# A change to a kernel

A Trainium2 kernel in raw Bass. Each change is traced through the code before it is run; then its result is given, and at the end why.

## The kernel

This version passes the check below. Parts that the changes do not touch are left out, as marked.

~~~python
from contextlib import ExitStack
import concourse.bass as bass
from concourse import mybir
F32 = mybir.dt.float32
F32R = mybir.dt.float32r
U8 = mybir.dt.uint8
I32 = mybir.dt.int32
U32 = mybir.dt.uint32
ALU = mybir.AluOpType
ACT = mybir.ActivationFunctionType
AX = mybir.AxisListType
P = 128
# ... lines 13 to 16 left out
def lm_tower(nc, x, emb, attn_w, router_w, w1, b1, w2, b2, gamma, beta,
             W_in, conv_w, conv_b, A_log, dt_bias, Dskip, norm_w, W_out,
             tri_w1, tri_b1, tri_w2, tri_b2, out):
    B, T = x.shape
    V, D = emb.shape
    E, _, F = w1.shape
    FT = F // P
    CONV, _, TAPS = conv_w.shape
    H = A_log.shape[0]
    DI = norm_w.shape[0]
# ... lines 27 to 30 left out
    RR = B * V
    N2 = 2 * P
    NI = RR // N2
    NTILE = RR // P
    CH = T // P
    NCH = B * CH
    TOPK = 2
    NX = (TOPK * RR + E * (N2 - 1)) // N2
    NSL = 2 * NX
# ... lines 40 to 44 left out
    with ctx:
        def sb(name, shape, dt=F32):
            return ctx.enter_context(nc.sbuf_tensor(name, shape, dt))
        def sem(name):
            return ctx.enter_context(nc.semaphore(name))
        bank = [ctx.enter_context(nc.psum_tensor(f"bank{i}", [P, BANK], F32)) for i in range(8)]
        REGION = 16384 + 1920
        early = ExitStack()
        x_hi, x_lo = (early.enter_context(nc.sbuf_tensor(n, [P, 2, N2], F32R, side="right")) for n in ("x_hi", "x_lo"))
        up_w = early.enter_context(nc.sbuf_tensor("up_w", [P, 4, W12], F32R, side="right"))
        down_w = early.enter_context(nc.sbuf_tensor("down_w", [P, 4, W3], F32, side="right"))
        region = [early.enter_context(nc.sbuf_tensor("early", [P, REGION - 4 * N2 - 4 * (W12 + W3)], F32, side="right"))]
        xrow_r = up_w[:, :, 0:2 * D].rearrange("p q (j d) -> p q j d", j=2)
        place = [0]
        def phase():
            place[0] = 0
        def take(shape, dt=F32):
            size = 1
            for s in shape[1:]:
                size *= s
            view = region[0][0:shape[0], place[0]:place[0] + size]
            place[0] += size
            assert place[0] <= region[0].shape[1], place[0]
            if dt != F32:
                view = view.bitcast(dt)
            if len(shape) > 2:
                axes = "abcd"[:len(shape) - 1]
                view = view.rearrange(f"p ({' '.join(axes)}) -> p {' '.join(axes)}",
                                      **dict(zip(axes[1:], shape[2:])))
            return view
        ident = sb("ident", [P, P])
        upper = sb("upper", [P, P])
        later = sb("later", [P, P])
        later_r = ctx.enter_context(nc.sbuf_tensor("later_r", [P, P], F32R))
# ... lines 79 to 84 stand in the diff
        onehot = sb("onehot", [V, B, T], U8)
        hT = sb("hT", [P, RR])
        xT = sb("xT", [P, RR])
        arena = sb("arena", [P, NCH * P])
# ... lines 89 to 98 stand in the diff
        phase()
        emb_sb = take([V, D])
        attn_sb = take([D, D])
        router_sb = sb("router_sb", [D, E])
        b1_rows = take([E * FT, P])
        NZX = 2 * DI + 2 * NS
        win_rows = take([P, NZX // P, D])
        windt_rows = take([H, D])
# ... lines 107 to 117 left out
        normw_rows = take([DI // P, P])
        wout_rows = take([D, DI])
        wout_T = sb("wout_T", [P, DI // P, D])
        tri1_rows = take([P, P])
        tri2_rows = take([P, P])
# ... lines 123 to 126 left out
        counts = sb("counts", [V, B])
        rden = sb("rden", [V, B])
        lne = take([V, D])
        lneT = take([D, V])
        projT = take([D, V])
        tanh_s = take([V, V])
        expT = take([V, V])
# ... lines 134 to 154 stand in the diff
        row_id = take([P, NTILE])
        place[0] = kept
        mask, placed, prod = (take([P, NTILE, E]) for _ in range(3))
        total, cum, carry = (take([P, E, NTILE]) for _ in range(3))
        tiles_more = take([P, E, RR // N2])
        tiles_of = take([P, 4, E])
# ... lines 161 to 169 stand in the diff
        slot_row = sb("slot_row", [P, NSL], U32)
        tile_ei = sb("tile_ei", [P, NX], I32)
        xd = nc.dram_tensor("xd", [RR, D], F32, kind="Internal").ap()
        hd = nc.dram_tensor("hd", [RR, D], F32, kind="Internal").ap()
        sd = nc.dram_tensor("sd", [RR, 3 * D], F32, kind="Internal").ap()
        yd = nc.dram_tensor("yd", [NX * N2, D], F32, kind="Internal").ap()
# ... lines 176 to 186 left out
        place[0] = NTILE * D
# ... lines 188 to 195 left out
        def rounded(name, shape):
            return ctx.enter_context(nc.sbuf_tensor(name, shape, F32R, side="right"))
# ... lines 198 to 236 left out
        h3_bns = sb("h3_bns", [P, NCH, 6])
        TD = 4
        phase()
        NT = NCH // TD
        h3_s = take([P, 5, NCH])
        xn = take([P, 2, TD, D])
        xnT = take([P, 2, TD * P])
# ... lines 244 to 254 stand in the diff
        S = {n: sem(n) for n in names}
        class Chain:
            def __init__(self, eng, name):
                self.eng, self.sem, self.base, self.n = eng, S[name], 0, 0
            def start(self, base):
                self.base, self.n = base, 0
            def link(self, ins):
                self.n += 1
                ins.then_inc(self.sem, 1)
                self.eng.wait_ge(self.sem, self.base + self.n)
        def bc_rows(ap, n):
            return ap.unsqueeze(0).to_broadcast([n] + list(ap.shape))
        def turn(m, r, lag):
            return m + (r - lag) // 4
        def rolling(eng, step, count, body, depth, first=0):
            first = max(first, -(-depth // body))
            full = count // body
            for k in range(first * body):
                step(k // body, k % body, lambda lag: k >= lag)
            with eng.Fori(first, full) as m:
                for r in range(body):
                    step(m, r, lambda lag: True)
            for k in range(full * body, count + depth):
                step(k // body, k % body, lambda lag: k - lag < count)
        def wait_past(eng, name, value):
            if not (isinstance(value, int) and value <= 0):
                eng.wait_ge(S[name], value)
# ... lines 282 to 298 stand in the diff
                    (windt_rows[:, :], W_in[NZX:NZX + H, :]),
                    (wout_rows[:, :], W_out), (tri1_rows[:, :], tri_w1), (tri2_rows[:, :], tri_w2),
                    (normw_rows, norm_w.rearrange("(c p) -> c p", p=P)),
                    (tap_col[:, :, :], conv_w.rearrange("(c p) o k -> p c (o k)", p=P)),
                    (alog_bc[:, :], bc_rows(A_log, P)), (dtb_bc[:, :], bc_rows(dt_bias, V)),
                    (trib1_col[:, :], tri_b1.unsqueeze(1)), (trib2_bc[:, :], bc_rows(tri_b2, P))]
            rout += [(d_bc[:, c, :], bc_rows(Dskip, P)) for c in range(CH)]
# ... lines 306 to 333 stand in the diff
                sp.dma_start(up_w[:, r:r + 1, :].bitcast(F32), up_t[:, bass.ds(e, 1), :]).then_inc(S[f"ring{r}"], 16)
                wait_past(sp, "f_y", k - 3)
                sp.dma_start(down_w[:, r:r + 1, :], down_t[:, bass.ds(e, 1), :]).then_inc(S[f"ld_d{r}"], 16)
            def expert_sp(m, r, valid):
                k = 4 * m + r
# ... lines 339 to 346 stand in the diff
                    sp.dma_start(yd.rearrange("(n p) d -> p n d", p=P)[:, bass.ds(2 * (k - 4), 2), :], yrow[:, r]).then_inc(
                        S[f"st{r}"], 16)
            sp.wait_ge(S["ld_ffn"], 16 * N_FFN)
            sp.wait_ge(S["w1_cut"], 2)
            sp.wait_ge(S["x_slot"], 1)
            rolling(sp, expert_sp, NX, 4, 4)
            def combine_sp(m, r, valid):
                k = 4 * m + r
                if valid(3):
                    q = (r - 3) % 4
                    rows = sd.rearrange("(n p) d -> p n d", p=P)[:, bass.ds(k - 3, 1), :]
                    sp.wait_ge(S["x_slot"], 1)
# ... lines 359 to 361 left out
                    sp.dma_start(rows[:, :, 2 * D:3 * D], h2[:, q:q + 1, :]).then_inc(S[f"row_st{q}"], 16)
            rolling(sp, combine_sp, NTILE, 4, 3)
            def sequence_sp(m, r, valid):
# ... lines 365 to 369 left out
                if valid(0):
                    sp.wait_ge(S["s_dt"], 1)
                    wait_past(sp, "k_hg", k - 3)
                    sp.dma_start(rows_r[:, r:r + 1, :].bitcast(F32), sd.rearrange("(b v) d -> v b d", v=V)[:, bass.ds(k, 1), :]).then_inc(
# ... lines 374 to 379 left out
            with sp.Fori(1, NT // 4 + 1) as m:
                for q in range(4):
                    sp.wait_ge(S["m_fin"], 4 * m - 3 + q)
                    sp.dma_start(rows[:, bass.ds(4 * TD * m - (4 - q) * TD, TD), :], fin[:, q]).then_inc(S[f"st{q}"], 16)
# ... lines 384 to 386 left out
        def _(pool):
            g = nc.gpsimd
            g.memset(ident[:, :], 0.0).then_inc(S["zero_ok"], 1)
            g.memset(upper[:, :], 1.0).then_inc(S["zero_ok"], 1)
            g.memset(later[:, :], 1.0).then_inc(S["zero_ok"], 1)
            pool.wait_ge(S["zero_ok"], 3)
            g.affine_select(out=ident[:, :], in_=ident[:, :], compare_op=ALU.not_equal, fill=1.0, base=0,
                            pattern=[[-1, P]], channel_multiplier=1).then_inc(S["const_ok"], 1)
            g.affine_select(out=upper[:, :], in_=upper[:, :], compare_op=ALU.is_ge, fill=0.0, base=0,
                            pattern=[[1, P]], channel_multiplier=-1).then_inc(S["const_ok"], 1)
            g.affine_select(out=later[:, :], in_=later[:, :], compare_op=ALU.is_gt, fill=0.0, base=0,
                            pattern=[[-1, P]], channel_multiplier=1).then_inc(S["const_ok"], 1)
            g.iota(vocab[:, :], pattern=[[0, 1]], base=0, channel_multiplier=1,
# ... lines 400 to 430 stand in the diff
                    wait_past(pool, "f_tr", i - 3)
                    wait_past(pool, "f_xb", i - 3)
                    for j in range(2):
                        gather(xg[:, i % 4, j, :], xd, slot_row[:, 2 * i + j:2 * i + j + 1], f"ga{i % 4}")
                k = i - 2
                if k >= 0:
# ... lines 437 to 439 left out
                    g.tensor_tensor(xb[:, k % 2].rearrange("p (j d) -> p j d", d=D), xg[:, k % 4],
                                    down_w[:, k % 4, F:F + D].unsqueeze(1).to_broadcast([P, 2, D]), ALU.add).then_inc(S["f_xb"], 1)
# ... lines 442 to 447 left out
            pool.wait_ge(S["s_dt"], 1)
# ... lines 449 to 453 left out
            g.tensor_copy(upper_r[:, :], upper[:, :]).then_inc(S["zero_ok"], 1)
# ... lines 455 to 458 left out
            def step(m, r, valid):
# ... lines 460 to 465 left out
                if valid(0):
# ... lines 467 to 472 left out
                    for part, masks in enumerate((amask_hi, amask_lo)):
                        g.affine_select(out=masks[:, 0], in_=steps[:, 0, part * H:(part + 1) * H].unsqueeze(2).to_broadcast([P, H, P]),
                                        compare_op=ALU.is_ge, fill=0.0, base=0, pattern=[[0, H], [1, P]],
                                        channel_multiplier=-1).then_inc(S["k_mask"], 1)
# ... lines 477 to 487 left out
                if valid(1):
# ... lines 489 to 491 left out
                    g.affine_select(out=decay[:, s], in_=decay[:, s], compare_op=ALU.is_ge, fill=0.0, base=0, pattern=[[0, CH], [0, H], [1, P]],
                                    channel_multiplier=-1).then_inc(S["k_ms"], 1)
# ... lines 494 to 518 left out
                if valid(0):
# ... lines 520 to 525 left out
                    for part, masks in enumerate((amask_hi, amask_lo)):
                        g.affine_select(out=masks[:, 1], in_=steps[:, 1, part * H:(part + 1) * H].unsqueeze(2).to_broadcast([P, H, P]),
                                        compare_op=ALU.is_ge, fill=0.0, base=0, pattern=[[0, H], [1, P]],
                                        channel_multiplier=-1).then_inc(S["k_mask"], 1)
            rolling(pool, step, B, 4, 5, 2)
            pool.wait_ge(S["k_fin"], B)
            def mlp_pool(m, r, valid):
                k = 4 * m + r
                if valid(0):
                    now = k - 3 if isinstance(k, int) else pool.snap(k - 3)
                    pool.wait_ge(S["k_fin"], B)
                    wait_past(pool, "m_fin", now)
                    g.tensor_tensor(res[:, r], h3[:, bass.ds(k * TD * P, TD * P)].rearrange("p (c d) -> p c d", d=D),
                                    trib2_bc[:, :].unsqueeze(1).to_broadcast([P, TD, D]), ALU.add).then_inc(S["m_res"], 1)
            rolling(pool, mlp_pool, NT, 4, 3)
        @block.tensor
# ... lines 542 to 548 stand in the diff
            pe.wait_ge(S["ld_att"], 16 * N_ATT)
# ... lines 550 to 615 stand in the diff
                pe.wait_ge(S["n_lo"], t + 1)
                pe.wait_ge(S[f"ring{s}"], 16 * (count + 1))
                for hb in range(FT // 2):
# ... lines 619 to 823 left out
            def mlp_pe(m, r, valid):
# ... lines 825 to 832 left out
                if valid(2):
                    q = r % 2
                    pe.wait_ge(S["m_xtc"], k - 1)
                    wait_past(pe, "m_gel", k - 3)
                    mm(bank[2 + q][:, :], tri1_T[:, :], xnT[:, q, :], start=True, stop=True).then_inc(S["m_1"], 1)
                if valid(3):
                    q = (r - 1) % 2
                    pe.wait_ge(S["m_gel"], k - 2)
# ... lines 841 to 846 left out
        def _(act):
            a = nc.scalar
            act.wait_ge(S["e_var"], 1)
            a.activation(stat[0:V, 9:10], stat[0:V, 8:9], ACT.Sqrt).then_inc(S["e_sd"], 1)
            act.wait_ge(S["e_pe"], 3)
# ... lines 852 to 881 stand in the diff
                k = 4 * m + r
                if valid(0):
                    act.wait_ge(S["f_tr"], k + 1)
                    wait_past(act, "f_up", 2 * (k - 1))
                    a.copy(x_hi[:, r % 2, :], bank[6 + r % 2][:, 0:N2]).then_inc(S["n_hi"], 1)
                for hb in range(FT // 2):
                    if valid(1):
# ... lines 889 to 892 left out
                        for f in range(2):
                            ft = 2 * hb + f
                            last = a.activation(hid[:, s % 2, ft, :], bank[2 * (s % 2) + hb][:, f * N2:(f + 1) * N2], ACT.Relu,
                                                bias=up_w[:, s, 2 * F + ft:2 * F + ft + 1].bitcast(F32))
                        last.then_inc(S["f_relu"], 1)
                    if valid(3) and hb == 0:
                        s = (r - 3) % 2
                        act.wait_ge(S["n_var"], k - 2)
# ... lines 901 to 924 left out
            def step(m, r, valid):
# ... lines 926 to 956 left out
                if valid(1):
# ... lines 958 to 960 left out
                    a.activation(acc[:, s, 0, :], P_X[:, 0 * T:1 * T], ACT.Identity, bias=bias_col[:, 0:1],
                                 scale=tap_col[:, 0, TAPS - 1:TAPS]).then_inc(S["k_t1"], 1)
                    a.activation(acc[:, s, 1, :], P_X[:, 1 * T:2 * T], ACT.Identity, bias=bias_col[:, 1:2],
                                 scale=tap_col[:, 1, TAPS - 1:TAPS]).then_inc(S["k_t1"], 1)
                if valid(1):
# ... lines 966 to 968 left out
                    a.activation(acc[:, s, 2, :], P_BC[:, 0:T], ACT.Identity, bias=bias_col[:, 2:3],
                                 scale=tap_col[:, 2, TAPS - 1:TAPS]).then_inc(S["k_t1"], 1)
# ... lines 971 to 1018 left out
            a.activation(h3_s[:, 3, :], h3_s[:, 2, :], ACT.Sqrt, bias=eps_ln[:, :], scale=1.0 / D).then_inc(S["f_sdm"], 1)
            def mlp_act(m, r, valid):
                k = 4 * m + r
                if valid(1):
                    q = (r - 1) % 2
                    act.wait_ge(S["m_xt"], k)
                    wait_past(act, "m_1", k - 2)
                    a.copy(xnT[:, q, :], bank[q][:, :]).then_inc(S["m_xtc"], 1)
                if valid(2):
                    act.wait_ge(S["m_1"], k - 1)
                    wait_past(act, "m_2", k - 3)
                    a.activation(gel[:, r % 2, :], bank[2 + r % 2][:, :], ACT.Gelu, bias=trib1_col[:, :]).then_inc(S["m_gel"], 1)
            rolling(act, mlp_act, NT, 4, 3)
        @block.vector
        def _(dve):
            v = nc.vector
            chain = Chain(dve, "dchain")
            link = chain.link
            dve.wait_ge(S["ld_att"], 16 * N_ATT)
# ... lines 1038 to 1043 stand in the diff
            dve.wait_ge(S["e_pe"], 1)
# ... lines 1045 to 1059 stand in the diff
            dve.wait_ge(S["w_tr"], 2)
            v.tensor_copy(win_T[:, BANK:NZX], bank[1][:, 0:P])
            v.tensor_copy(windt_T[:, :], bank[1][:, P:P + H])
            link(v.tensor_copy(normw_col[:, :], bank[1][:, P + H:P + H + DI // P]))
            v.tensor_scalar(tap_col[:, :, :], tap_col[:, :, :], 0.5, None, ALU.mult)
            v.tensor_scalar(bias_col[:, :], bias_col[:, :], 0.5, None, ALU.mult)
            for c in range(DI // P):
                last = v.tensor_scalar(wout_T[:, c, :], bank[1][:, (2 + c) * P - 64:(3 + c) * P - 64], normw_col[:, c:c + 1], None, ALU.mult)
            last.then_inc(S["w_trc"], 1)
            dve.wait_ge(S["w_tr"], 3)
# ... lines 1070 to 1121 stand in the diff
            dve.wait_ge(S["r_ge"], 1)
            link(v.tensor_scalar(gates[:, :, 1], gexp[:, :], 1.0, None, ALU.add))
            v.memset(carry[:, :, 0:1], 0.0)
            link(v.reciprocal(gates[:, :, 0], gates[:, :, 1]))
# ... lines 1126 to 1128 left out
            dve.wait_ge(S["x_cnt"], 1)
# ... lines 1130 to 1142 left out
            link(v.tensor_tensor(cum, cum, tiles_of[:, 2].unsqueeze(2).to_broadcast([P, E, NTILE]), ALU.add))
            link(v.tensor_tensor(placed, bank[0][:, 0:NTILE * E].rearrange("p (n e) -> p n e", e=E), cum.rearrange("p e n -> p n e"), ALU.add))
            for s in range(TOPK):
                link(v.tensor_tensor(prod, pick[:, s], placed, ALU.mult))
                link(v.tensor_reduce(pos[:, s, 0], prod, AX.X, ALU.add))
            v.tensor_copy(pos_u[:, :, :], pos[:, :, 0])
# ... lines 1149 to 1164 stand in the diff
                    dve.wait_ge(S["n_hi"], k + 1)
                    v.tensor_tensor(x_lo[:, r % 2, :], bank[6 + r % 2][:, 0:N2], x_hi[:, r % 2, :].bitcast(F32), ALU.subtract).then_inc(S["n_lo"], 1)
                if valid(3):
                    q, s = (r - 3) % 4, (r - 3) % 2
                    dve.wait_ge(S["n_sd"], k - 2)
                    v.reciprocal(rsd[:, s, :], sdv[:, s, :])
# ... lines 1171 to 1174 left out
                    last.then_inc(S["f_ug"], 1)
                    wait_past(dve, f"st{q}", 16 * turn(m, r, 3))
                    dve.wait_ge(S["f_ug"], k - 2)
# ... lines 1178 to 1180 left out
                    last.then_inc(S["f_y"], 1)
# ... lines 1182 to 1205 left out
                    v.tensor_scalar(x2[:, s, :], h2[:, (r - 1) % 4, :], g_agg[:, s, 0:1], g_rs[:, s:s + 1], ALU.subtract, ALU.mult).then_inc(S["g_x"], 1)
# ... lines 1207 to 1232 left out
            v.tensor_tensor(dt_t[:, 1, :], dt_t[:, 0, :], dt_t[:, 2, :], ALU.max).then_inc(S["s_v"], 1)
            dve.wait_ge(S["s_e"], 1)
            v.tensor_scalar(dt_t[:, 2, :], dt_t[:, 1, :], 1.0, None, ALU.add).then_inc(S["s_v"], 1)
# ... lines 1236 to 1250 left out
            v.tensor_tensor(dt_all[:, :, 3 * H:4 * H], by_seq[:, 1], dt_all[:, :, 2 * H:3 * H].bitcast(F32), ALU.subtract).then_inc(S["s_dt"], 1)
# ... lines 1252 to 1398 left out
~~~

## The check

Each version is built for the chip and then run in the instruction-level simulator with its race detector on. The run must end, and the outputs must be finite and agree with the reference within bounds. A version can fail by a data race, a semaphore race, a deadlock, NaN or inf, wrong values, a read of memory that it has not written, or a refusal by the build. The simulator fills memory that was never written with NaN and refuses most reads of bytes that still belong to an earlier tile.

## Change 1, to the kernel above

~~~diff
--- before.py
+++ after.py
@@ -79,6 +79,7 @@
         mean_w = sb("mean_w", [P, P])
         vocab = sb("vocab", [V, 1])
         experts8 = sb("experts8", [P, E])
+        rev8 = sb("rev8", [P, E])
         half_pow = sb("half_pow", [P, 1])
         eps_ln = sb("eps_ln", [P, 1])
         eps_ffn = sb("eps_ffn", [P, 1])
@@ -89,10 +90,8 @@
         up_t = arena[:, 0:E * W12].rearrange("p (e w) -> p e w", e=E)
         down_t = arena[:, E * W12:E * (W12 + W3)].rearrange("p (e w) -> p e w", e=E)
         RAW = E * W12
-        TOKB = 8
-        TOKN = 4
-        tok = arena[0:V, 2 * E * F:2 * E * F + TOKN * TOKB * T].bitcast(I32).rearrange(
-            "p (n b t) -> p n b t", n=TOKN, b=TOKB)
+        tok_r = x_hi[0:B, 0, :]
+        sel_r = x_hi[0:B, 1, 0:B]
         h3 = arena[:, :]
         region_first = region[0]
         region[0] = xT
@@ -134,21 +133,28 @@
         stat = sb("stat", [P, 16])
         GA = 4
         weighted = take([V, 2, GA, D])
-        h1rows = take([V, 2, GA, D])
+        embc = take([V, D])
+        ssq = take([V, 4, GA])
+        sdv_h = take([V, 4, GA])
+        rstd_h = take([V, 4, GA])
+        spare = down_w[0:V, :, :].rearrange("v q w -> v (q w)")[:, 0:7 * GA * D].rearrange("v (q j d) -> v q j d", q=7, j=GA)
+        h1rows, crows = spare[:, 0:4], spare[:, 4:7]
+        tok_i = take([B, T], I32)
         region[0] = region_first
         phase()
         logits = take([P, NK * 2, E])
-        top_v = take([P, NTILE, 8])
-        top_i = take([P, NTILE, 8], U32)
-        idxs = take([P, NTILE, TOPK])
+        top_v = take([P, TOPK, NTILE])
+        first = take([P, TOPK, NTILE])
+        score = take([P, 2, NTILE, E])
         gdiff = take([P, NTILE])
         gexp = take([P, NTILE])
         pick = take([P, TOPK, NTILE, E])
         pos = take([P, TOPK, 3, NTILE])
         kept = place[0]
         w1_sb = take([P, E, F])
-        cen2, sqr2, xT_now, xrows = (take([P, 2, N2]) for _ in range(4))
-        dev, rstd = (take([P, N2]) for _ in range(2))
+        csq = take([V, 2, GA, D])
+        xrows = take([V, 4, GA, D])
+        unused = csq.rearrange("v s j d -> v (s j d)").rearrange("v (n t) -> v n t", t=T)
         count_tile = take([P, NX])
         count_lo = take([P, P])
         count_hi = take([P, NSL])
@@ -161,9 +167,9 @@
         tile_past = take([P, NX, E - 1])
         tile_e = take([P, NX])
         HOT = 8
-        lo_hot = take([P, HOT, P])
-        hi_row = take([P, HOT, NSL])
-        assert place[0] <= kept + E * F + 9 * N2
+        lo_hot = [x.rearrange("p s n -> p (s n)").rearrange("p (q w) -> p q w", w=P) for x in (x_hi, x_lo)]
+        hi_hot = take([P, HOT, NSL])
+        hi_row = up_w[:, 0, 0:HOT * NSL].rearrange("p (q w) -> p q w", w=NSL)
         count256 = sb("count256", [P, RR // N2])
         gates = sb("gates", [P, NTILE, TOPK])
         pos_u = sb("pos_u", [P, TOPK, NTILE], U32)
@@ -244,11 +250,10 @@
         gel = take([P, 2, TD * P])
         res = take([P, 4, TD, D])
         fin = take([P, 4, TD, D])
-        names = """ld_att ld_w1 w1_cut ld_ffn ld_rout ld_h const_ok zero_ok tok_ld0 tok_ld1 tok_ld2 tok_ld3 tok_used dchain e_var
-            e_sd e_ln e_pe e_cp e_tanh e_exp e_cnt e_den e_rden w_tr w_trc at_w at_num at_h at_t at_s r_mean r_c r_sq
-            r_var r_sd r_x r_tr r_xf r_lg r_gd r_ge row_st0 row_st1 x_mask x_cnt x_hot x_hotu x_slot ring0 ring1 ring2
+        names = """ld_att ld_w1 w1_cut ld_ffn ld_rout ld_h const_ok zero_ok tok_ld tok_r tok_b tok_used dchain e_var
+            e_sd e_ln e_pe e_cp e_tanh e_exp e_cnt e_cnta e_den e_rden w_tr w_trc at_w at_num at_h at_c at_sq at_ss at_sd at_rs at_x at_t at_s r_lg r_gd r_ge row_st0 row_st1 x_mask x_cnt x_hot x_hit x_hotu x_slot ring0 ring1 ring2
             ring3 ld_d0 ld_d1 ld_d2 ld_d3 ga0 ga1 ga2 ga3 st0 st1 st2 st3 f_tr n_hi n_lo f_up f_relu f_dn f_xb n_sum n_bn
-            n_var n_sd f_ug f_y g_ha n_rs g_x g_tx g_cx rchain s_raw s_v s_e s_l s_dt f_st f_sdm m_xn m_xt m_xtc m_1 m_gel
+            n_var n_sd f_ug f_y g_ha n_rs g_x g_tx g_cx s_raw s_v s_e s_l s_dt f_st f_sdm m_xn m_xt m_xtc m_1 m_gel
             m_2 m_res m_fin row_st2 row_st3 cz0 cz1 k_bn k_br k_brc k_cb k_ms k_cv k_dec k_dtf k_dtp k_dts k_e0 k_eg
             k_egx k_fin k_gt k_hg k_hgc k_hot k_m k_mask k_out k_p k_pw k_rs k_s k_seg k_sq k_st k_stc k_t1 k_thb
             k_thx k_tr k_trc k_x k_xdt k_xg k_xr k_xsk k_xtl k_y k_yf k_yo k_ys k_z k_zs k_zt""".split()
@@ -282,17 +287,18 @@
         def held(eng, value):
             return value if isinstance(value, int) else eng.snap(value)
         TAPS_LEFT = TAPS - 1
+        COUNT_DVE = B // 2 - 12
+        COUNT_ACT = range(COUNT_DVE)
         N_ATT, N_ROUT, N_FFN = 2, 13 + CH + CB, 3 + E
-        ROWS_BEFORE = [16 * (B // GA // 2 + (NI + 1 - q) // 2) if q < 2 else 0 for q in range(4)]
+        ROWS_BEFORE = [32 * (B // GA // 4) for q in range(4)]
         ROWS_STORED = [ROWS_BEFORE[q] + 32 * ((NTILE + 3 - q) // 4) for q in range(4)]
         block = ctx.enter_context(nc.Block())
         @block.sync
         def _(sp):
+            sp.dma_start(tok_i, x).then_inc(S["tok_ld"], 16)
             att = [(emb_sb[:, :], emb), (attn_sb[:, :], attn_w)]
             for dst, src in att:
                 sp.dma_start(dst, src).then_inc(S["ld_att"], 16)
-            for n in range(TOKN):
-                sp.dma_start(tok[:, n], bc_rows(x[n * TOKB:(n + 1) * TOKB, :], V)).then_inc(S[f"tok_ld{n}"], 16)
             sp.dma_start(w1_sb, w1.rearrange("e d f -> d e f")).then_inc(S["ld_w1"], 16)
             rout = [(router_sb[:, :], router_w), (b1_rows[:, :], b1.rearrange("e (c p) -> (e c) p", p=P)),
                     (win_rows[:, :, :], W_in[0:NZX, :].rearrange("(c p) d -> p c d", p=P)),
@@ -306,28 +312,19 @@
             rout += [(bias_col[:, c:c + 1], conv_b[c * P:(c + 1) * P].unsqueeze(1)) for c in range(CB)]
             for dst, src in rout:
                 sp.dma_start(dst, src).then_inc(S["ld_rout"], 16)
-            for n in range(TOKN, B // TOKB):
-                sp.wait_ge(S["tok_used"], n - TOKN + 1)
-                sp.dma_start(tok[:, n % TOKN], bc_rows(x[n * TOKB:(n + 1) * TOKB, :], V)).then_inc(
-                    S[f"tok_ld{n % TOKN}"], 16)
-            sp.wait_ge(S["tok_used"], B // TOKB)
             for n, src in enumerate((b2, gamma, beta)):
                 sp.dma_start(down_t[:, :, F + n * D:F + (n + 1) * D], bc_rows(src, P)).then_inc(S["ld_ffn"], 16)
             for e in range(E):
                 sp.dma_start(down_t[:, e, 0:F].rearrange("p (c d) -> p c d", d=D),
                              w2[e].rearrange("(c p) d -> p c d", p=P)).then_inc(S["ld_ffn"], 16)
-            def attention_sp(m, r, valid):
-                k = 2 * m + r
-                sp.wait_ge(S["at_h"], k + 1)
-                sp.dma_start(hd.rearrange("(b v) d -> v b d", v=V)[:, bass.ds(k * GA, GA), :], h1rows[:, r]).then_inc(
-                    S[f"row_st{r}"], 16)
-            rolling(sp, attention_sp, B // GA, 2, 0)
-            def routing_sp(m, r, valid):
-                k = 2 * m + r
-                sp.wait_ge(S["r_xf"], k + 1)
-                sp.dma_start(xd.rearrange("(n p) d -> p n d", p=P)[:, bass.ds(2 * k, 2), :],
-                             xrows[:, r].rearrange("p (n d) -> p n d", d=D)).then_inc(S[f"row_st{r}"], 16)
-            rolling(sp, routing_sp, NI, 2, 0)
+            for k in range(B // GA + 1):
+                q, p = k % 4, (k - 1) % 4
+                if k < B // GA:
+                    sp.wait_ge(S["at_h"], k + 1)
+                    sp.dma_start(hd.rearrange("(b v) d -> v b d", v=V)[:, k * GA:(k + 1) * GA, :], h1rows[:, q]).then_inc(S[f"row_st{q}"], 16)
+                if k >= 1:
+                    sp.wait_ge(S["at_x"], k)
+                    sp.dma_start(xd.rearrange("(b v) d -> v b d", v=V)[:, (k - 1) * GA:k * GA, :], xrows[:, p]).then_inc(S[f"row_st{p}"], 16)
             def expert_weights(m, r, k):
                 e = sp.value_load(tile_ei[0:1, bass.ds(k, 1)], min_val=0, max_val=E - 1)
                 wait_past(sp, "f_relu", 2 * (k - 3))
@@ -339,8 +336,8 @@
                 if valid(0):
                     expert_weights(m, r, k)
                 if isinstance(m, int) and k == 3:
-                    for q in range(2):
-                        sp.wait_ge(S[f"row_st{q}"], 16 * (B // GA // 2))
+                    for q in range(4):
+                        sp.wait_ge(S[f"row_st{q}"], ROWS_BEFORE[q])
                     sp.dma_start(hrows, hd.rearrange("(n p) d -> p n d", p=P)).then_inc(S["ld_h"], 16)
                 if valid(4):
                     sp.wait_ge(S["f_y"], k - 3)
@@ -400,31 +397,36 @@
                    allow_small_or_imprecise_dtypes=True).then_inc(S["const_ok"], 1)
             g.iota(experts8[:, :], pattern=[[1, E]], base=0, channel_multiplier=0,
                    allow_small_or_imprecise_dtypes=True).then_inc(S["const_ok"], 1)
+            pool.wait_ge(S["const_ok"], 1)
+            g.tensor_copy(sel_r, ident[0:B, 0:B]).then_inc(S["const_ok"], 1)
+            g.iota(rev8[:, :], pattern=[[-1, E]], base=E, channel_multiplier=0,
+                   allow_small_or_imprecise_dtypes=True).then_inc(S["const_ok"], 1)
             g.memset(mean_w[:, :], 1.0 / D).then_inc(S["const_ok"], 1)
             g.memset(half_pow[:, :], 0.5).then_inc(S["const_ok"], 1)
             g.memset(eps_ln[:, :], EPS_LN).then_inc(S["const_ok"], 1)
             g.memset(eps_ffn[:, :], EPS_FFN).then_inc(S["const_ok"], 1)
             for t, n, scale, per in ((count256, RR // N2, N2, 0), (count_tile, NX, 1, 0), (count_lo, P, 1, 0),
                                      (count_hi, NSL, 1, 0), (row_id, NTILE, P, 1)):
-                g.iota(t[:, :], pattern=[[scale, n]], base=0, channel_multiplier=per,
+                g.iota(t[:, :], pattern=[[scale, n]], base=-RR // 2 if t is row_id else 0, channel_multiplier=per,
                        allow_small_or_imprecise_dtypes=True).then_inc(S["const_ok"], 1)
             pool.wait_ge(S["ld_w1"], 16)
-            pool.wait_ge(S["tok_used"], B // TOKB)
             g.tensor_copy(up_t[:, :, 0:F].bitcast(F32R), w1_sb).then_inc(S["w1_cut"], 1)
             pool.wait_ge(S["w1_cut"], 1)
             g.tensor_tensor(up_t[:, :, F:2 * F].bitcast(F32R), w1_sb, up_t[:, :, 0:F], ALU.subtract).then_inc(S["w1_cut"], 1)
-            def routing_pool(m, r, valid):
-                k = 2 * m + r
-                if valid(0):
-                    pool.wait_ge(S["r_c"], k + 1)
-                    wait_past(pool, "r_var", k - 1)
-                    g.tensor_tensor(sqr2[:, r], cen2[:, r], cen2[:, r], ALU.mult).then_inc(S["r_sq"], 1)
-            rolling(pool, routing_pool, NI, 2, 2)
+            pool.wait_ge(S["e_ln"], 1)
+            for k in range(B // GA):
+                q, s, c = k % 4, k % 2, k % 3
+                pool.wait_ge(S["at_c"], k + 1)
+                wait_past(pool, "at_ss", k - 1)
+                g.tensor_tensor(csq[:, s], crows[:, c], crows[:, c], ALU.mult).then_inc(S["at_sq"], 1)
+                wait_past(pool, f"row_st{q}", 32 * (k // 4))
+                g.tensor_tensor(h1rows[:, q].rearrange("v j d -> v (j d)"), crows[:, c].rearrange("v j d -> v (j d)"),
+                                stat[0:V, 6:7].to_broadcast([V, GA * D]), ALU.add).then_inc(S["at_h"], 1)
             def gather(dst, src, rows, sem):
                 g.indirect_dma_start(out=dst, out_offset=None, in_=src,
                                      in_offset=bass.IndirectOffsetOnAxis(ap=rows, axis=0)).then_inc(S[sem], 16)
-            for q in range(2):
-                pool.wait_ge(S[f"row_st{q}"], 16 * ((NI + 1 - q) // 2 + B // GA // 2))
+            for q in range(4):
+                pool.wait_ge(S[f"row_st{q}"], ROWS_BEFORE[q])
             pool.wait_ge(S["x_slot"], 1)
             for i in range(NX + 2):
                 if i < NX:
@@ -542,7 +544,7 @@
         def _(pe):
             t = nc.tensor
             mm = t.matmul
-            pe.wait_ge(S["const_ok"], 14)
+            pe.wait_ge(S["const_ok"], 16)
             pe.wait_ge(S["e_ln"], 1)
             t.transpose(bank[3][:, 0:V], lne[:, :], ident[0:V, 0:V]).then_inc(S["e_pe"], 1)
             pe.wait_ge(S["e_cp"], 1)
@@ -550,66 +552,60 @@
             mm(bank[3][:, 128:128 + V], attn_sb[:, :], lneT[:, :], start=True, stop=True).then_inc(S["e_pe"], 1)
             pe.wait_ge(S["e_cp"], 2)
             mm(bank[3][0:V, 256:256 + V], lneT[:, :], projT[:, :], start=True, stop=True).then_inc(S["e_pe"], 1)
-            pe.wait_ge(S["ld_rout"], 16 * N_ROUT)
-            for c in range(4):
-                last = t.transpose(bank[0][:, c * P:(c + 1) * P], win_rows[:, c, :], ident[:, :])
-            last.then_inc(S["w_tr"], 1)
-            t.transpose(bank[1][:, 0:P], win_rows[:, 4, :], ident[:, :])
-            t.transpose(bank[1][:, P:P + H], windt_rows[:, :], ident[0:H, 0:H])
-            t.transpose(bank[1][:, P + H:P + H + DI // P], normw_rows, ident[0:DI // P, 0:DI // P])
-            for c in range(DI // P):
-                last = t.transpose(bank[1][:, (2 + c) * P - 64:(3 + c) * P - 64], wout_rows[:, c * P:(c + 1) * P], ident[:, :])
-            last.then_inc(S["w_tr"], 1)
-            t.transpose(bank[2][:, 0:P], tri1_rows[:, :], ident[:, :])
-            t.transpose(bank[2][:, P:2 * P], tri2_rows[:, :], ident[:, :])
-            t.transpose(bank[2][:, 2 * P:2 * P + E * FT], b1_rows[:, :], ident[0:E * FT, 0:E * FT]).then_inc(S["w_tr"], 1)
+            pe.wait_ge(S["tok_r"], 1)
+            for n in range(B // 2):
+                wait_past(pe, "tok_used", n - 3)
+                for b in range(2 * n, 2 * n + 2):
+                    last = mm(bank[4 + n % 4][0:V, (b % 2) * T:(b % 2 + 1) * T], sel_r[:, b:b + 1].to_broadcast([B, V]), tok_r, start=True, stop=True)
+                last.then_inc(S["tok_b"], 1)
+                if n == 23:
+                    pe.wait_ge(S["ld_rout"], 16 * N_ROUT)
+                    for c in range(4):
+                        last = t.transpose(bank[0][:, c * P:(c + 1) * P], win_rows[:, c, :], ident[:, :])
+                    last.then_inc(S["w_tr"], 1)
+                    t.transpose(bank[1][:, 0:P], win_rows[:, 4, :], ident[:, :])
+                    t.transpose(bank[1][:, P:P + H], windt_rows[:, :], ident[0:H, 0:H])
+                    t.transpose(bank[1][:, P + H:P + H + DI // P], normw_rows, ident[0:DI // P, 0:DI // P])
+                    for c in range(DI // P):
+                        last = t.transpose(bank[1][:, (2 + c) * P - 64:(3 + c) * P - 64], wout_rows[:, c * P:(c + 1) * P], ident[:, :])
+                    last.then_inc(S["w_tr"], 1)
+                    t.transpose(bank[2][:, 0:P], tri1_rows[:, :], ident[:, :])
+                    t.transpose(bank[2][:, P:2 * P], tri2_rows[:, :], ident[:, :])
+                    t.transpose(bank[2][:, 2 * P:2 * P + E * FT], b1_rows[:, :], ident[0:E * FT, 0:E * FT]).then_inc(S["w_tr"], 1)
             pe.wait_ge(S["e_exp"], 1)
             pe.wait_ge(S["e_cnt"], 1)
+            pe.wait_ge(S["e_cnta"], 2 * COUNT_DVE)
+            pe.wait_ge(S["tok_used"], B // 2)
             mm(bank[4][0:V, 0:B], expT[:, :], counts[:, :], start=True, stop=True).then_inc(S["e_den"], 1)
-            pe.wait_ge(S["w_trc"], 3)
-            def attention_pe(m, r, valid):
-                k = 2 * m + r
-                if valid(0):
+            def logits_of(k):
+                pe.wait_ge(S["at_s"], k + 1)
+                for n in range(k * GA * V // P, (k + 1) * GA * V // P):
+                    last = mm(bank[0][:, n * E:(n + 1) * E], hT[:, n * P:(n + 1) * P], router_sb[:, :], start=True, stop=True)
+                last.then_inc(S["r_lg"], 1)
+            for k in range(B // GA + 4):
+                if k < B // GA:
                     pe.wait_ge(S["at_w"], k + 1)
-                    wait_past(pe, "at_h", k - 1)
-                    mm(bank[r][0:V, :], expT[:, :], weighted[:, r].rearrange("p j d -> p (j d)"),
+                    wait_past(pe, "at_c", k - 1)
+                    mm(bank[5 + k % 2][0:V, :], expT[:, :], weighted[:, k % 2].rearrange("p j d -> p (j d)"),
                        start=True, stop=True).then_inc(S["at_num"], 1)
-                if valid(1):
-                    pe.wait_ge(S["at_h"], k)
-                    wait_past(pe, "at_s", k - 2)
+                if 0 <= k - 3 < B // GA:
+                    pe.wait_ge(S["at_x"], k - 2)
+                    wait_past(pe, "at_s", k - 4)
                     for j in range(GA):
-                        last = t.transpose(bank[3 - r][:, j * V:(j + 1) * V], h1rows[:, 1 - r, j, :], ident[0:V, 0:V])
+                        last = t.transpose(bank[(3, 7)[(k - 3) % 2]][:, j * V:(j + 1) * V], xrows[:, (k - 3) % 4, j, :], ident[0:V, 0:V])
                     last.then_inc(S["at_t"], 1)
-            rolling(pe, attention_pe, B // GA, 2, 1)
-            pe.wait_ge(S["at_s"], B // GA)
-            def routing_pe(m, r, valid):
-                k = 2 * m + r
-                if valid(0):
-                    wait_past(pe, "r_c", k)
-                    mm(bank[0][:, 0:N2], mean_w[:, :], hT[:, bass.ds(k * N2, N2)], start=True, stop=True).then_inc(S["r_mean"], 1)
-                if valid(1):
-                    pe.wait_ge(S["r_sq"], k)
-                    wait_past(pe, "r_sd", k - 1)
-                    mm(bank[1][:, 0:N2], mean_w[:, :], sqr2[:, 1 - r], start=True, stop=True).then_inc(S["r_var"], 1)
-                if valid(2):
-                    pe.wait_ge(S["r_x"], k - 1)
-                    wait_past(pe, "r_lg", k - 2)
-                    for j in range(2):
-                        last = mm(bank[3][:, j * E:(j + 1) * E], xT_now[:, r, j * P:(j + 1) * P], router_sb[:, :], start=True, stop=True)
-                    wait_past(pe, "r_xf", k - 2)
-                    for j in range(2):
-                        last = t.transpose(bank[2][:, j * P:(j + 1) * P], xT_now[:, r, j * P:(j + 1) * P], ident[:, :])
-                    last.then_inc(S["r_tr"], 1)
-            rolling(pe, routing_pe, NI, 2, 2)
+                if k >= 4:
+                    if k == 4:
+                        pe.wait_ge(S["w_trc"], 3)
+                    logits_of(k - 4)
             pe.wait_ge(S["x_mask"], 1)
-            pe.wait_ge(S["r_xf"], NI)
             mm(bank[0][:, 0:NTILE * E], upper[:, :], mask.rearrange("p n e -> p (n e)"), start=True, stop=True)
             mm(bank[1][:, 0:NTILE * E], mean_w[:, :], mask.rearrange("p n e -> p (n e)"), start=True, stop=True).then_inc(S["x_cnt"], 1)
             for c in range(NTILE * TOPK // 4):
                 pe.wait_ge(S["x_hot"], c + 1)
                 for j in range(4):
                     q = 4 * c + j
-                    last = mm(bank[4][:, 0:NSL], lo_hot[:, q % HOT, :], hi_row[:, q % HOT, :],
+                    last = mm(bank[4][:, 0:NSL], lo_hot[c % 2][:, j, :], hi_row[:, q % HOT, :],
                               start=(q == 0), stop=(q == NTILE * TOPK - 1))
                 last.then_inc(S["x_hotu"], 1)
             def up(t, s, count):
@@ -852,30 +848,25 @@
             a.activation(tanh_s[:, :], bank[3][0:V, 256:256 + V], ACT.Tanh).then_inc(S["e_tanh"], 1)
             act.wait_ge(S["e_tanh"], 1)
             a.activation(expT[:, :], tanh_s[:, :], ACT.Exp).then_inc(S["e_exp"], 1)
+            for n in COUNT_ACT:
+                act.wait_ge(S["tok_used"], n + 1)
+                for b in range(2 * n, 2 * n + 2):
+                    wait_past(act, "e_cnta", b - 3)
+                    a.activation(unused[:, b % 4, :], onehot[:, b, :], ACT.Copy, accum_out=counts[:, b:b + 1]).then_inc(S["e_cnta"], 1)
             act.wait_ge(S["e_cnt"], 1)
-            act.wait_ge(S["e_rden"], 1)
-            def attention_act(m, r, valid):
-                k = 2 * m + r
-                if valid(0):
+            act.wait_ge(S["e_cnta"], 2 * COUNT_DVE)
+            for k in range(B // GA + 3):
+                if k < B // GA:
                     wait_past(act, "at_num", k - 1)
                     for j in range(GA):
-                        last = a.activation(weighted[:, r, j, :], lne[:, :], ACT.Copy, scale=counts[:, bass.ds(k * GA + j, 1)])
+                        last = a.activation(weighted[:, k % 2, j, :], lne[:, :], ACT.Copy, scale=counts[:, k * GA + j:k * GA + j + 1])
                     last.then_inc(S["at_w"], 1)
-                if valid(2):
-                    act.wait_ge(S["at_t"], k - 1)
-                    a.copy(hT[:, bass.ds((k - 2) * GA * V, GA * V)], bank[2 + r][:, 0:GA * V]).then_inc(S["at_s"], 1)
-            rolling(act, attention_act, B // GA, 2, 2)
-            def routing_act(m, r, valid):
-                k = 2 * m + r
-                if valid(1):
-                    act.wait_ge(S["r_var"], k)
-                    wait_past(act, "r_x", k - 1)
-                    a.activation(dev[:, :], bank[1][:, 0:N2], ACT.Sqrt, bias=eps_ln[:, :]).then_inc(S["r_sd"], 1)
-                if valid(2):
-                    act.wait_ge(S["r_tr"], k - 1)
-                    wait_past(act, f"row_st{r}", 16 * (m - 1 + B // GA // 2))
-                    a.copy(xrows[:, r], bank[2][:, 0:N2]).then_inc(S["r_xf"], 1)
-            rolling(act, routing_act, NI, 2, 2)
+                if 0 <= k - 1 < B // GA:
+                    act.wait_ge(S["at_ss"], k)
+                    a.activation(sdv_h[:, (k - 1) % 4, :], ssq[:, (k - 1) % 4, :], ACT.Sqrt, bias=eps_ln[0:V, :], scale=1.0 / D).then_inc(S["at_sd"], 1)
+                if k >= 3:
+                    act.wait_ge(S["at_t"], k - 2)
+                    a.copy(hT[:, (k - 3) * GA * V:(k - 2) * GA * V], bank[(3, 7)[(k - 3) % 2]][:, 0:GA * V]).then_inc(S["at_s"], 1)
             act.wait_ge(S["r_gd"], 1)
             a.activation(gexp[:, :], gdiff[:, :], ACT.Exp).then_inc(S["r_ge"], 1)
             def expert_act(m, r, valid):
@@ -1038,6 +1029,7 @@
             link(v.bn_stats(stat[0:V, 0:6], emb_sb[:, :]))
             link(v.bn_aggr(stat[0:V, 6:8], stat[0:V, 0:6]))
             v.tensor_scalar(stat[0:V, 8:9], stat[0:V, 7:8], EPS_LN, None, ALU.add).then_inc(S["e_var"], 1)
+            v.tensor_scalar(embc[:, :], emb_sb[:, :], stat[0:V, 6:7], None, ALU.subtract)
             dve.wait_ge(S["e_sd"], 1)
             link(v.reciprocal(stat[0:V, 10:11], stat[0:V, 9:10]))
             v.tensor_scalar(lne[:, :], emb_sb[:, :], stat[0:V, 6:7], stat[0:V, 10:11], ALU.subtract, ALU.mult).then_inc(S["e_ln"], 1)
@@ -1045,15 +1037,17 @@
             v.tensor_copy(lneT[:, :], bank[3][:, 0:V]).then_inc(S["e_cp"], 1)
             dve.wait_ge(S["e_pe"], 2)
             v.tensor_copy(projT[:, :], bank[3][:, 128:128 + V]).then_inc(S["e_cp"], 1)
-            dve.wait_ge(S["const_ok"], 14)
-            for n in range(B // TOKB):
-                dve.wait_ge(S[f"tok_ld{n % TOKN}"], 16 * (n // TOKN + 1))
-                hots = onehot[:, n * TOKB:(n + 1) * TOKB, :]
-                ins = v.tensor_scalar(hots, tok[:, n % TOKN], vocab[:, :], None, ALU.is_equal)
-                ins.then_inc(S["tok_used"], 1)
-                dve.wait_ge(S["tok_used"], n + 1)
-                last = v.tensor_reduce(counts[:, n * TOKB:(n + 1) * TOKB], hots, AX.X, ALU.add)
-            last.then_inc(S["e_cnt"], 1)
+            dve.wait_ge(S["const_ok"], 16)
+            dve.wait_ge(S["tok_ld"], 16)
+            v.tensor_copy(tok_r, tok_i).then_inc(S["tok_r"], 1)
+            for n in range(B // 2):
+                dve.wait_ge(S["tok_b"], n + 1)
+                v.tensor_scalar(onehot[:, 2 * n:2 * n + 2, :].rearrange("v b t -> v (b t)"), bank[4 + n % 4][0:V, :], vocab[:, :], None,
+                                ALU.is_equal).then_inc(S["tok_used"], 1)
+            dve.wait_ge(S["tok_used"], B // 2)
+            v.tensor_reduce(counts[:, 2 * COUNT_DVE:B], onehot[:, 2 * COUNT_DVE:B, :], AX.X, ALU.add).then_inc(S["e_cnt"], 1)
+            dve.wait_ge(S["e_den"], 1)
+            v.reciprocal(rden[:, :], bank[4][0:V, 0:B]).then_inc(S["e_rden"], 1)
             dve.wait_ge(S["w_tr"], 1)
             v.tensor_scalar(win_T[:, 0:DI], bank[0][:, 0:DI], 0.5, None, ALU.mult)
             v.tensor_copy(win_T[:, DI:BANK], bank[0][:, DI:BANK]).then_inc(S["w_trc"], 1)
@@ -1070,52 +1064,43 @@
             v.tensor_tensor(tri1_T[:, :], bank[2][:, 0:P], upper[:, :], ALU.mult)
             v.tensor_tensor(tri2_T[:, :], bank[2][:, P:2 * P], upper[:, :], ALU.mult)
             v.tensor_copy(up_t[:, :, 2 * F:W12], bank[2][:, 2 * P:2 * P + E * FT].rearrange("p (e c) -> p e c", e=E)).then_inc(S["w_trc"], 1)
-            dve.wait_ge(S["e_den"], 1)
-            v.reciprocal(rden[:, :], bank[4][0:V, 0:B]).then_inc(S["e_rden"], 1)
             dve.wait_ge(S["e_rden"], 1)
-            def attention_dve(m, r, valid):
-                k = 2 * m + r
-                if valid(0):
+            for k in range(B // GA + 2):
+                if k < B // GA:
                     dve.wait_ge(S["at_num"], k + 1)
-                    wait_past(dve, "at_t", k - 1)
-                    wait_past(dve, f"row_st{r}", 16 * m)
+                    wait_past(dve, "at_h", k - 2)
+                    wait_past(dve, "at_x", k - 2)
                     for j in range(GA):
-                        last = v.scalar_tensor_tensor(out=h1rows[:, r, j, :], in0=bank[r][0:V, j * D:(j + 1) * D],
-                                                      scalar=rden[:, bass.ds(k * GA + j, 1)],
-                                                      in1=emb_sb[:, :], op0=ALU.mult, op1=ALU.add)
-                    last.then_inc(S["at_h"], 1)
-            rolling(dve, attention_dve, B // GA, 2, 1)
-            dve.wait_ge(S["at_s"], B // GA)
-            def routing_dve(m, r, valid):
-                k = 2 * m + r
-                if valid(0):
-                    wait_past(dve, "r_x", k - 1)
-                    dve.wait_ge(S["r_mean"], k + 1)
-                    v.tensor_tensor(cen2[:, r], hT[:, bass.ds(k * N2, N2)], bank[0][:, 0:N2], ALU.subtract).then_inc(S["r_c"], 1)
-                if valid(1):
-                    dve.wait_ge(S["r_sd"], k)
-                    v.reciprocal(rstd[:, :], dev[:, :]).then_inc(S["rchain"], 1)
-                    wait_past(dve, "r_tr", k - 2)
-                    dve.wait_ge(S["rchain"], k)
-                    v.tensor_tensor(xT_now[:, 1 - r], cen2[:, 1 - r], rstd[:, :], ALU.mult).then_inc(S["r_x"], 1)
-                if valid(2):
-                    dve.wait_ge(S["r_tr"], k - 1)
-                    v.tensor_copy(logits[:, bass.ds(2 * (k - 2), 2), :].rearrange("p j e -> p (j e)"), bank[3][:, 0:2 * E]).then_inc(S["r_lg"], 1)
-            rolling(dve, routing_dve, NI, 2, 2)
-            dve.wait_ge(S["r_lg"], NI)
-            for n in range(NTILE):
-                last = v.max(top_v[:, n, :], logits[:, n, :])
-            link(last)
-            for n in range(NTILE):
-                last = v.max_index(top_i[:, n, :], top_v[:, n, :], logits[:, n, :])
-            link(last)
-            link(v.tensor_copy(idxs[:, :, :], top_i[:, :, 0:2]))
-            v.tensor_tensor(gdiff[:, :], top_v[:, :, 1], top_v[:, :, 0], ALU.subtract).then_inc(S["r_gd"], 1)
-            every = experts8[:, :].unsqueeze(1).to_broadcast([P, NTILE, E])
+                        last = v.scalar_tensor_tensor(out=crows[:, k % 3, j, :], in0=bank[5 + k % 2][0:V, j * D:(j + 1) * D],
+                                                      scalar=rden[:, k * GA + j:k * GA + j + 1], in1=embc[:, :], op0=ALU.mult, op1=ALU.add)
+                    last.then_inc(S["at_c"], 1)
+                if k >= 2:
+                    q = (k - 2) % 4
+                    dve.wait_ge(S["at_sd"], k - 1)
+                    v.reciprocal(rstd_h[:, q, :], sdv_h[:, q, :]).then_inc(S["at_rs"], 1)
+                if 0 <= k - 1 < B // GA:
+                    dve.wait_ge(S["at_sq"], k)
+                    v.tensor_reduce(ssq[:, (k - 1) % 4, :], csq[:, (k - 1) % 2], AX.X, ALU.add).then_inc(S["at_ss"], 1)
+                if k >= 2:
+                    dve.wait_ge(S["at_rs"], k - 1)
+                    wait_past(dve, f"row_st{q}", 32 * ((k - 2) // 4))
+                    wait_past(dve, "at_t", k - 5)
+                    v.tensor_tensor(xrows[:, q], crows[:, (k - 2) % 3], rstd_h[:, q, :].unsqueeze(2).to_broadcast([V, GA, D]), ALU.mult).then_inc(S["at_x"], 1)
+            def each(ap):
+                return ap.unsqueeze(2).to_broadcast([P, NTILE, E])
+            every = rev8[:, :].unsqueeze(1).to_broadcast([P, NTILE, E])
+            dve.wait_ge(S["r_lg"], B // GA)
             dve.wait_ge(S["w1_cut"], 2)
+            link(v.tensor_copy(logits[:, :, :].rearrange("p n e -> p (n e)"), bank[0][:, 0:NTILE * E]))
             for s in range(TOPK):
-                last = v.tensor_tensor(pick[:, s], every, idxs[:, :, s].unsqueeze(2).to_broadcast([P, NTILE, E]), ALU.is_equal)
-            link(last)
+                link(v.tensor_reduce(top_v[:, s, :], logits[:, :, :], AX.X, ALU.max))
+                link(v.tensor_tensor(score[:, 0], logits[:, :, :], each(top_v[:, s, :]), ALU.is_equal))
+                link(v.tensor_tensor(score[:, 1], score[:, 0], every, ALU.mult))
+                link(v.tensor_reduce(first[:, s, :], score[:, 1], AX.X, ALU.max))
+                link(v.tensor_tensor(pick[:, s], every, each(first[:, s, :]), ALU.is_equal))
+                if s == 0:
+                    link(v.scalar_tensor_tensor(out=logits[:, :, :], in0=pick[:, s], scalar=-3.0e38, in1=logits[:, :, :], op0=ALU.mult, op1=ALU.add))
+            v.tensor_tensor(gdiff[:, :], top_v[:, 1, :], top_v[:, 0, :], ALU.subtract).then_inc(S["r_gd"], 1)
             v.tensor_tensor(mask, pick[:, 0], pick[:, 1], ALU.add).then_inc(S["x_mask"], 1)
             v.memset(carry, 1.0)
             v.memset(tiles_of[:, 3], 1.0)
@@ -1149,16 +1134,20 @@
             link(v.tensor_scalar(pos[:, :, 1], pos[:, :, 0], (P - 1) / 2.0, 1.0 / P, ALU.subtract, ALU.mult))
             link(v.tensor_scalar(pos[:, :, 1], pos[:, :, 1], 12582912.0, 12582912.0, ALU.add, ALU.subtract))
             link(v.scalar_tensor_tensor(out=pos[:, :, 2], in0=pos[:, :, 1], scalar=-float(P), in1=pos[:, :, 0], op0=ALU.mult, op1=ALU.add))
-            for c in range(NTILE * TOPK // 4):
+            for c in range(NTILE // 2):
+                o, n = 4 * (c % 2), 2 * c
+                def four(ap, width):
+                    return ap.rearrange("p (s n) w -> p s n w", s=TOPK) if width is None else ap.unsqueeze(3).to_broadcast([P, TOPK, 2, width])
                 wait_past(dve, "x_hotu", c - 1)
-                for j in range(4):
-                    q = 4 * c + j
-                    n, s = divmod(q, TOPK)
-                    v.tensor_scalar(lo_hot[:, q % HOT, :], count_lo, pos[:, s, 2, n:n + 1], None, ALU.is_equal)
-                    last = v.tensor_scalar(hi_row[:, q % HOT, :], count_hi, pos[:, s, 1, n:n + 1], row_id[:, n:n + 1], ALU.is_equal, ALU.mult)
-                last.then_inc(S["x_hot"], 1)
+                v.tensor_tensor(four(lo_hot[c % 2], None), count_lo.unsqueeze(1).unsqueeze(1).to_broadcast([P, TOPK, 2, P]),
+                                four(pos[:, :, 2, n:n + 2], P), ALU.is_equal)
+                v.tensor_tensor(four(hi_hot[:, o:o + 4, :], None), count_hi.unsqueeze(1).unsqueeze(1).to_broadcast([P, TOPK, 2, NSL]),
+                                four(pos[:, :, 1, n:n + 2], NSL), ALU.is_equal).then_inc(S["x_hit"], 1)
+                dve.wait_ge(S["x_hit"], c + 1)
+                v.tensor_tensor(four(hi_row[:, o:o + 4, :], None), four(hi_hot[:, o:o + 4, :], None),
+                                row_id[:, n:n + 2].unsqueeze(1).unsqueeze(3).to_broadcast([P, TOPK, 2, NSL]), ALU.mult).then_inc(S["x_hot"], 1)
             dve.wait_ge(S["x_hotu"], NTILE * TOPK // 4)
-            v.tensor_copy(slot_row[:, :], bank[4][:, 0:NSL]).then_inc(S["x_slot"], 1)
+            v.tensor_scalar(slot_row[:, :], bank[4][:, 0:NSL], float(RR // 2), None, ALU.add).then_inc(S["x_slot"], 1)
             def expert_dve(m, r, valid):
                 k = 4 * m + r
                 if valid(0):
~~~

### Trace

1. Hunks in the diff's order.
 - `rev8` added; `TOKB`/`tok` leave `arena`; `tok_r`, `sel_r` become views of `x_hi`.
 - `h1rows` (4 slots) and `crows` (3) become views of `down_w`; `embc`, `ssq`, `sdv_h`, `rstd_h`, `tok_i` are added in the `xT` region; `score`, `first`, `csq`, `xrows` in the early region.
 - `lo_hot` moves onto `x_hi`/`x_lo`, `hi_row` onto `up_w`; an assert goes.
 - Semaphores renamed; `ROWS_BEFORE` becomes `32 * (B // GA // 4)` on four semaphores.
 - SP: one token load, unrolled stores to `hd` and `xd`.
 - Pool: `sel_r`, `rev8`, `csq`, `h1rows`; PE: token broadcast on banks 4-7, attention on 5/6, transposes on 3/7, logits in bank 0.
 - ACT: counts by `accum_out`, Sqrt, copies to `hT`.
 - DVE: centred rows, top-2 by max and mask, batched one-hots, `slot_row` plus RR/2.

2. Sizes. `bank[5 + k % 2][0:V, :]` takes GA*D = 512, so D = 128. The old `tok` ends at 2*E*F + 8192, which with E = 8, F = 512 is 16384 = B*256 for B = 64, T = 256. Then `B // 2` = 32, n == 23 is reached, `COUNT_DVE` = 20, and there are 16 attention blocks. W3 = F + 3D = 896, so `down_w` is 4*896 = 3584 columns, exactly the 7*GA*D used. V is not printed, so the early region's total cannot be formed.

3. Constants. `const_ok` was 3 selects, 2 iotas, 4 memsets, 5 iotas = 14; `sel_r` and `rev8` make 16, and both waits say 16. The `const_ok` 1 wait before `sel_r` can be met first only by the `ident` select, Pool being FIFO. Closed.

4. Token broadcast. PE waits `tok_r` 1, then for n = 0..31 waits `tok_used` n-3 before bank 4 + n%4. At n = 4 it needs 1, the DVE read of bank 4; at n = 31 it needs 28, the read of n = 27. Two first-matmuls share a bank on disjoint columns; the Trainium skill's PSUM page says a first matmul clears bits, not data, so the first half survives. DVE compares after `tok_b` n+1.

5. Counts. ACT does b = 0..39 after `tok_used`, giving `e_cnta` 40 = 2*20; DVE reduces 40..63. PE waits for both before `e_den`. `unused` is `csq` as 4 slots of 256; Pool writes `csq` only after `at_c`, which follows `at_num`, `at_w` and ACT's counting. Closed.

6. Could the unrolled pipeline lock? k = 0: ACT `at_w` 1, PE `at_num` 1, DVE `at_c` 1, Pool `at_sq` 1 and `at_h` 1, SP stores block 0. k = 1: ACT posts `at_w` 2 before waiting `at_ss` 1, which DVE posts in its k = 1 after `at_num` 2. k = 2: DVE waits `at_sd` 1, posted by ACT at k = 1, then posts `at_x` 1. PE k = 3 waits `at_x` 1; ACT k = 3 waits `at_t` 1. Middle, k = 8: Pool waits `row_st0` 64, blocks 0 and 4 of both streams; SP issued xd block 4 at its k = 5, needing only `at_h` 6 and `at_x` 5. Last: PE k = 19 does `logits_of(15)`, needing `at_s` 16 from ACT k = 18. No cycle.

7. Slot reuse. `crows` slot k%3: block k-3 is released by `at_h` k-2 and `at_x` k-2. `xrows` slot: `row_st{q}` and `at_t` k-5 release block k-6. Banks 5/6: `at_c` k-1 covers block k-2. Banks 3/7: `at_s` k-4 covers block k-5. `row_st{q}` carries two stores a round, and the next hd store follows Pool's wait for the full 32, so early increments cannot stand in for a missing one.

8. Values. `lne` rows have zero mean, so `embc` plus the weighted sum is h1 minus its mean, and Pool adds `stat[0:V, 6:7]` back. Sqrt uses scale 1/D and `eps_ln`. `rev8` = E - e makes the maximum pick the lowest index on ties. Row ids are shifted by -RR/2 and restored at `slot_row`; the pairing (s n) is the same in `lo_hot` and `hi_row`.

9. Arena. SP now loads `down_t` and Pool cuts `up_t` with no `tok_used` wait; `tok` no longer lives there. Closed. `lo_hot` over `tok_r` and `sel_r` follows all token matmuls through `tok_used` 32.

10. Who next writes `down_w`, which holds `h1rows`? `sp.dma_start(down_w[:, r:r + 1, :], ...)` in `expert_weights`. Does every hd store finish reading first? SP waits `ld_ffn`, `w1_cut` 2, `x_slot` 1; for k = 0 `wait_past(sp, "f_y", k - 3)` emits nothing. The loads at k = 0..3 cover columns 0..3583, and `h1rows` is columns 0..2047.

11. Does `x_slot` imply those stores? It follows DVE's chain back to `at_x` 16. DVE's last waits are `32 * ((k - 2) // 4)`, which for blocks 12..15 is 96. Pool's at k = 12..15 are 96 as well. Full completion is 128. The full counts of the hd stores of blocks 12..15, one per slot, are therefore not awaited.

12. Where is 128 awaited? Pool waits `ROWS_BEFORE` before its gathers, but nothing it posts reaches SP before k = 0. SP waits it only under `isinstance(m, int) and k == 3`, after `expert_weights` for k = 0, 1, 2 and 3. Before the change `h1rows` lay in `xT`, out of reach of these loads.

13. Does the common SP queue order them? The Trainium skill's DMA page says nothing orders DMAs across the 16 engines and that the completion semaphore is the ordering a kernel has. The store spans V partitions and the load 128, so one engine's order does not close it. In time the stores are long over, since the routing work lies between, yet no wait records it.

14. Other reuse of the moved buffers: `hi_row` in `up_w` is released by `x_hotu` before `x_slot`; `crows` by `at_h` and `at_x`. These close.

15. Forecast: the pipeline and arithmetic hold, and no lock was found. The remaining fault is the expert weight load into `down_w` against the last `h1rows` stores, unordered on every schedule though far apart in time. A race report is the likeliest first failure; a pass remains possible if the detector takes one queue's transfers as ordered.

Verdict before the run: it fails with a data race (chance of passing: 45 in 100).

### Result

The version failed with a data race.

~~~text
RaceCondition: Single-core race (core 0)
WRITE(down_w) without proper synchronization with prior op READ(down_w) that updates row_st1 to 112, but this WRITE only waited on row_st1 >= 96. Both are SDMA packets (numbered per (queue, engine) ring, over the whole run, in the order their producers registered them): prior is packets on HWDGE queue of SP (qSPDynamicHW) engines 0,1,2,3 (#58 on engine 0); current is packets on HWDGE queue of SP (qSPDynamicHW) engines 0,1,2,3,4,5,6,7,8,9,10,11,12,13,14,15 (#66 on engine 0): the two DMAs spray these bytes over their engines differently (or the simulator does not know which engine moves which by [cut]
Prior Instruction I-136 :  SP DMACopy wait:S[at_h]>=14 out=[dt.float32@hd_set+452608:[[128, 68], [8704, 4], [1, 128]]] in=[dt.float32@down_w_set+512:[[3584, 68], [128, 4], [1, 128]]] queue=qSPDynamicHW mode=Copy oob_is_err=True cce_op=AluOpType.bypass single_packet=False ant_dge_precooked=True  update:S[row_st1]+=16
Current Instruction I-176 :  SP DMACopy out=[dt.float32@down_w_set:[[3584, 128], [1, 896]]] in=[dt.float32@arena_set:R[SP_tmp_174][[16384, 128], [1, 896]]] queue=qSPDynamicHW mode=Copy oob_is_err=True cce_op=AluOpType.bypass single_packet=False ant_dge_precooked=False  update:S[ld_d0]+=16
Prior Instruction Traceback:
  File 
~~~

## Trying a fix

Steps 10 to 12 found it: I-136 is the block 13 store (`at_h` 14, `h1rows` slot 1, raising `row_st1` to 112), and I-176 the first `down_w` load, with only 96 waited. Moving SP's full `ROWS_BEFORE` wait ahead of `rolling(sp, expert_sp, ...)` covers all four slots.

~~~diff
--- before.py
+++ after.py
@@ -337,6 +337,4 @@
                     expert_weights(m, r, k)
                 if isinstance(m, int) and k == 3:
-                    for q in range(4):
-                        sp.wait_ge(S[f"row_st{q}"], ROWS_BEFORE[q])
                     sp.dma_start(hrows, hd.rearrange("(n p) d -> p n d", p=P)).then_inc(S["ld_h"], 16)
                 if valid(4):
@@ -347,4 +345,6 @@
             sp.wait_ge(S["w1_cut"], 2)
             sp.wait_ge(S["x_slot"], 1)
+            for q in range(4):
+                sp.wait_ge(S[f"row_st{q}"], ROWS_BEFORE[q])
             rolling(sp, expert_sp, NX, 4, 4)
             def combine_sp(m, r, valid):
~~~

Each `row_st` semaphore receives four rounds of 32, all issued by SP before the moved wait, so 128 is reachable and every `h1rows` and `xrows` store has finished before the first weight load. The `hrows` load stays covered. No buffer or count changes. The remaining risk is a second race or wrong values, from the new buffer views or left-out lines, that the first report hid. Chance of passing: 75 in 100.

The patched version passed the check.

The run confirms that a wait for 128 on all four `row_st` semaphores before the first expert load removes the race, and that nothing else fails the check; the patched version was not run on a chip. It cures the fault. It gives up the overlap of the loads for k = 0..3, `up_w` included, with the last stores. Dropping the wait at k == 3 was tested only together with the earlier wait.

## Why change 1 failed

The rule comes from the Trainium skill's DMA page: nothing orders DMAs across engines, and only the full completion count shows that a DMA is done. Within one ring a later packet's write does come after an earlier packet's read, but the message has the store on engines 0 to 3 and the load on engines 0 to 15, so ring order does not cover all the shared bytes. Before the change `h1rows` lay in `xT`, out of reach of the expert loads, so SP's wait could stand after them. On a chip the hazard is real by that rule. The routing work between makes a hit unlikely (not run).

The trace in hindsight. The forecast of a race was right. Steps 10 to 12 decided it and hold. Step 13's argument matches the first of the two reasons that the message offers, with V = 68. Step 15's open doubt, whether the detector "takes one queue's transfers as ordered", is settled for this pair: it does not, and the message lists different engines for the two. "In time the stores are long over" in step 13 is an estimate (not run). Step 2's E = 8 was fitted, while 896 and 16384 reappear in the message. The patched version's run supports the closures in steps 3 to 9 for the simulator only.

To carry over. When a change moves a DMA store's source into a buffer that a later DMA load fills, compare the full count of the last stores with the counts actually awaited before the first load, since slot-reuse waits stop one round short. Ring order alone, with no other wait, can stand in for that wait only where the read and the write of each shared byte go through the same ring.
